# A change to a kernel

A Trainium2 kernel in Tile for eight cores. Each change is traced through the code before it is run; then its result is given, and at the end why.

## The inputs

From the reference program:

~~~python
kernel_name = 'mk_hybrid_d1_jaxref_r8_fc5d6f'
~~~

The reference program's inputs, by name, type and shape, before any split over the cores:

~~~text
L0_attn_a_x: bfloat16 [1, 2048, 128]
L0_attn_a_adaptive_scale: bfloat16 [16]
L0_attn_a_Wq: bfloat16 [1024, 128]
L0_attn_a_bq: bfloat16 [1024]
L0_attn_a_Wk: bfloat16 [1024, 128]
L0_attn_a_bk: bfloat16 [1024]
L0_attn_a_Wv: bfloat16 [1024, 128]
L0_attn_a_bv: bfloat16 [1024]
L0_attn_a_Wo: bfloat16 [128, 1024]
L0_attn_a_bo: bfloat16 [128]
L0_attn_a_gamma: bfloat16 [128]
L0_attn_a_beta: bfloat16 [128]
L0_attn_b_w_aq: bfloat16 [128, 8, 128]
L0_attn_b_w_ak: bfloat16 [128, 8, 128]
L0_attn_b_w_av: bfloat16 [128, 8, 128]
L0_attn_b_w_ao: bfloat16 [8, 128, 128]
L0_ffn_W1: bfloat16 [128, 512]
L0_ffn_b1: bfloat16 [512]
L0_ffn_W2: bfloat16 [512, 128]
L0_ffn_b2: bfloat16 [128]
~~~

## The kernel

This version passes the check below. Lines that stand in the diff are not repeated here, as marked.

~~~python
import math
import ml_dtypes
import numpy as np
import concourse.bass as bass
from concourse import masks, mybir
F32 = mybir.dt.float32
BF = mybir.dt.bfloat16
I32 = mybir.dt.int32
ACT = mybir.ActivationFunctionType
OP = mybir.AluOpType
AX = mybir.AxisListType
# ... lines 12 to 18 stand in the diff
RL_HI = math.exp(70.0)
NEG = -1e30
def input_shard_spec():
    eight = ("core_a", "core_b", "hbm")
    return {
        "L0_attn_a_Wq": (eight, None),
        "L0_attn_a_Wk": (eight, None),
        "L0_attn_a_Wv": (eight, None),
        "L0_attn_a_bq": (eight,),
        "L0_attn_a_adaptive_scale": (eight,),
        "L0_attn_b_w_aq": (None, eight, None),
        "L0_attn_b_w_ak": (None, eight, None),
        "L0_attn_b_w_av": (None, eight, None),
    }
def _rope_tables():
    half = 64
    f = np.power(10000.0, -np.arange(half, dtype=np.float64) / half)
    rad = np.arange(N, dtype=np.float64)[None, :] * f[:, None]
    c, s = np.cos(rad), np.sin(rad)
    return (
        np.concatenate([c, c], 0).astype(ml_dtypes.bfloat16),
# ... lines 40 to 45 stand in the diff
    x2 = g("L0_attn_a_x").rearrange("b n d -> (b n) d")
    out2 = out.rearrange("b n d -> (b n) d")
    cos_np, sin_np = _rope_tables()
    cos_d = nc.inline_tensor(cos_np, name="rope_cos")
    sin_d = nc.inline_tensor(sin_np, name="rope_sin")
    with (
        tc.sbuf_pool(name="cst", bufs=1) as cst,
        tc.sbuf_pool(name="big", bufs=1) as big,
        tc.sbuf_pool(name="wk", bufs=2) as wk,
        tc.sbuf_pool(name="pp", bufs=6) as pp,
        tc.psum_pool(name="ps", bufs=3) as ps,
    ):
        def s_ps():
            return ps.tile([128, 1024], F32, name="s_ps", tag="s", bufs=3)
        def m_ps(shape, dt):
            return ps.tile(shape, dt, name="m_ps", tag="m", bufs=1)
        def av_ps(shape):
            return ps.tile(shape, F32, name="av_ps", tag="av", bufs=1)
        nc.scalar.preload_act_table(ACT.Exp)
# ... lines 65 to 72 stand in the diff
        wv = cst.tile([128, 128], BF, name="wv")
        nc.scalar.dma_start(out=wkk[:], in_=g("L0_attn_a_Wk"))
        nc.scalar.dma_start(out=wq[:], in_=g("L0_attn_a_Wq"))
        nc.scalar.dma_start(out=wv[:], in_=g("L0_attn_a_Wv"))
        bq = cst.tile([128, 1], BF, name="bq")
        nc.scalar.dma_start(out=bq[:], in_=g("L0_attn_a_bq").unsqueeze(1))
        sc2 = cst.tile([128, 2], BF, name="sc2")
# ... lines 80 to 371 stand in the diff
        def gather(dst, src):
# ... lines 373 to 466 stand in the diff
~~~

## The check

Each version is built for the chip and then run in the instruction-level simulator with its race detector on. The run must end, and the outputs must be finite and agree with the reference within bounds. A version can fail by a data race, a semaphore race, a deadlock, NaN or inf, wrong values, a read of memory that it has not written, or a refusal by the build. The simulator fills memory that was never written with NaN and refuses most reads of bytes that still belong to an earlier tile. Tile gives a tile its slot at its first write; tiles of one tag take their slots in the order in which the code first writes them, while other ready work may be reordered; a deadlock over slots is found when the kernel is built. The race detector takes semaphore waits and drains, with what follows from them, as order. Queue order serves between TensorE's matmuls and transposes, except in the row-tile case below; on another engine it does not order a compute instruction's write after an earlier compute instruction's read, whatever the distance. It also counts as data races, when nothing orders them, two engines on one PSUM bank and 32-partition quadrant, reads included; two matmuls from different row tiles of one tiling mode into one bank and quadrant; and two Pool instructions in which different Q7 cores both read or both write the same 16 partitions, the cores being counted from each operand's start partition. A wait on an engine's compute instruction covers its earlier compute instructions. Most reads of SBUF or PSUM bytes last written under another tensor's name are refused, padding included.

## Change 1, to the kernel above

~~~diff
--- before.py
+++ after.py
@@ -12,7 +12,8 @@
 EPS = 1e-5
 N = 2048
 GROUPS = [list(range(8))]
-CHUNKS = [(0, 1024), (1024, 512), (1536, 512)]
+CHUNKS = [(0, 1024, 128, 1), (1024, 512, 64, 1), (1536, 256, 32, 1), (1792, 256, 128, 2)]
+LAST = len(CHUNKS) - 1
 SUB = 256
 SHIFT = 70.0
 RL_LO = math.exp(-80.0)
@@ -40,6 +41,10 @@
         np.concatenate([s, s], 0).astype(ml_dtypes.bfloat16),
     )
 def kernel(tc, ins, outs):
+    ET = mybir.EngineType
+    with tc.manual_schedule(engines={ET.PE, ET.Activation, ET.DVE, ET.Pool}):
+        _emit(tc, ins, outs)
+def _emit(tc, ins, outs):
     nc = tc.nc
     out = outs[0][:, :, :]
     g = lambda k: ins[k][tuple(slice(None) for _ in ins[k].shape)]
@@ -65,8 +70,8 @@
         xt = big.tile([128, 16, 128], BF, name="xt")
         for b in range(4):
             nc.sync.dma_start(
-                out=xt[:, 4 * b : 4 * b + 4, :],
-                in_=x2[512 * b : 512 * b + 512, :].rearrange("(p t) d -> p t d", t=4),
+                out=xt[:, 4 * b : 4 * b + 4, :].rearrange("p (k t) d -> p k t d", k=2),
+                in_=x2[512 * b : 512 * b + 512, :].rearrange("(k p t) d -> p k t d", k=2, t=2),
             )
         wq = cst.tile([128, 128], BF, name="wq")
         wkk = cst.tile([128, 128], BF, name="wkk")
@@ -80,292 +85,205 @@
         nc.scalar.dma_start(out=sc2[:], in_=g("L0_attn_a_adaptive_scale").unsqueeze(0).to_broadcast([128, 2]))
         ident = cst.tile([128, 128], BF, name="ident")
         masks.make_identity(nc, ident[:])
-        maskn = cst.tile([128, 128], BF, name="maskn")
-        nc.gpsimd.memset(maskn[:], 0.0)
-        nc.gpsimd.affine_select(out=maskn[:], in_=maskn[:], compare_op=OP.is_ge, fill=NEG, base=0, pattern=[[1, 128]], channel_multiplier=-1)
-        maskq = cst.tile([128, 128], BF, name="maskq")
-        nc.gpsimd.memset(maskq[:], 0.0)
-        nc.gpsimd.affine_select(out=maskq[:], in_=maskq[:], compare_op=OP.is_ge, fill=NEG, base=0, pattern=[[-1, 128]], channel_multiplier=1)
         half = cst.tile([128, 4], F32, name="half")
         nc.gpsimd.memset(half[:], -0.5)
-        phalf = cst.tile([128, 2], F32, name="phalf")
-        nc.gpsimd.memset(phalf[:], 0.5)
-        ones_f = cst.tile([128, 128], F32, name="ones_f")
-        nc.gpsimd.memset(ones_f[:], 1.0)
         ones_r = cst.tile([1, 128], BF, name="ones_r")
         nc.gpsimd.memset(ones_r[:], 1.0)
-        wo = cst.tile([128, 1024], BF, name="wo")
-        nc.sync.dma_start(out=wo[:], in_=g("L0_attn_a_Wo"))
-        bo = cst.tile([1, 128], BF, name="bo")
-        nc.sync.dma_start(out=bo[:], in_=g("L0_attn_a_bo").unsqueeze(0))
+        VA = big.tile([128, 16, 2, 65], BF, name="VA")
+        nc.gpsimd.memset(VA[:, :, :, 64:65], 1.0)
+        def load(name, shape, src, eng=nc.sync):
+            t = cst.tile(shape, BF, name=name)
+            eng.dma_start(out=t[:], in_=src)
+            return t
+        wo = load("wo", [128, 1024], g("L0_attn_a_Wo"))
+        bo = load("bo", [1, 128], g("L0_attn_a_bo").unsqueeze(0))
         bv = cst.tile([128, 8], BF, name="bv")
         with nc.allow_non_contiguous_dma(reason="1024 biases onto partitions, once"):
             nc.sync.dma_start(out=bv[:], in_=g("L0_attn_a_bv").rearrange("(s p) -> p s", p=128))
-        gam = cst.tile([128, 128], BF, name="gam")
-        nc.sync.dma_start(out=gam[:], in_=g("L0_attn_a_gamma").unsqueeze(0).to_broadcast([128, 128]))
-        bet = cst.tile([128, 128], BF, name="bet")
-        nc.sync.dma_start(out=bet[:], in_=g("L0_attn_a_beta").unsqueeze(0).to_broadcast([128, 128]))
-        w1 = cst.tile([128, 512], BF, name="w1")
-        nc.sync.dma_start(out=w1[:], in_=g("L0_ffn_W1"))
-        b1 = cst.tile([1, 512], BF, name="b1")
-        nc.sync.dma_start(out=b1[:], in_=g("L0_ffn_b1").unsqueeze(0))
-        w2 = cst.tile([128, 4, 128], BF, name="w2")
-        nc.sync.dma_start(out=w2[:], in_=g("L0_ffn_W2").rearrange("(i p) m -> p i m", p=128))
-        b2 = cst.tile([1, 128], BF, name="b2")
-        nc.sync.dma_start(out=b2[:], in_=g("L0_ffn_b2").unsqueeze(0))
-        waq = cst.tile([128, 128], BF, name="waq")
-        wak = cst.tile([128, 128], BF, name="wak")
-        wav = cst.tile([128, 128], BF, name="wav")
-        nc.sync.dma_start(out=waq[:], in_=g("L0_attn_b_w_aq").rearrange("m h d -> m (h d)"))
-        nc.sync.dma_start(out=wak[:], in_=g("L0_attn_b_w_ak").rearrange("m h d -> m (h d)"))
-        nc.sync.dma_start(out=wav[:], in_=g("L0_attn_b_w_av").rearrange("m h d -> m (h d)"))
-        wao = cst.tile([128, 8, 128], BF, name="wao")
-        nc.sync.dma_start(out=wao[:], in_=g("L0_attn_b_w_ao").rearrange("h d m -> d h m"))
-        cosT = big.tile([128, N], BF, name="cosT")
-        sinT = big.tile([128, N], BF, name="sinT")
-        nc.sync.dma_start(out=cosT[:], in_=cos_d[:, :])
-        nc.sync.dma_start(out=sinT[:], in_=sin_d[:, :])
         pid = nc.sync.partition_id()
         xo = []
-        for c, (t0, n) in enumerate(CHUNKS):
-            r = n // 8
-            t = cst.tile([128, 128], BF, name=f"xo{c}")
-            nc.sync.dma_start(out=t[:r, :], in_=x2[bass.ds(pid * r + t0, r), :])
+        for c, (t0, n, r, nt) in enumerate(CHUNKS):
+            t = cst.tile([128, nt, 128], BF, name=f"xo{c}")
+            if nt == 1:
+                nc.sync.dma_start(out=t[:r, 0, :], in_=x2[bass.ds(pid * r + t0, r), :])
+            else:
+                nc.sync.dma_start(out=t[:], in_=x2[t0 : t0 + n, :].rearrange("(j p) d -> p j d", p=128))
             xo.append(t)
-        def transpose_to(dst, src):
-            tp = m_ps([128, 128], BF)
-            nc.tensor.transpose(tp[:], src, ident[:])
-            nc.vector.tensor_copy(dst, tp[:])
+        gam = load("gam", [128, 128], g("L0_attn_a_gamma").unsqueeze(0).to_broadcast([128, 128]))
+        bet = load("bet", [128, 128], g("L0_attn_a_beta").unsqueeze(0).to_broadcast([128, 128]))
+        w1 = load("w1", [128, 512], g("L0_ffn_W1"))
+        b1 = load("b1", [1, 512], g("L0_ffn_b1").unsqueeze(0))
+        w2 = load("w2", [128, 4, 128], g("L0_ffn_W2").rearrange("(i p) m -> p i m", p=128))
+        b2 = load("b2", [1, 128], g("L0_ffn_b2").unsqueeze(0))
+        waq = load("waq", [128, 128], g("L0_attn_b_w_aq").rearrange("m h d -> m (h d)"))
+        wak = load("wak", [128, 128], g("L0_attn_b_w_ak").rearrange("m h d -> m (h d)"))
+        wav = load("wav", [128, 128], g("L0_attn_b_w_av").rearrange("m h d -> m (h d)"))
+        wao = load("wao", [128, 8, 128], g("L0_attn_b_w_ao").rearrange("h d m -> d h m"))
+        cosT = load("cosT", [128, N], cos_d[:, :])
+        sinT = load("sinT", [128, N], sin_d[:, :])
+        xn = big.tile([128, 16, 128], BF, name="xn")
+        xnT = big.tile([128, N], BF, name="xnT")
+        QT = big.tile([128, N], BF, name="QT")
+        KT = big.tile([128, N], BF, name="KT")
+        QB = big.tile([128, N], BF, name="QB")
+        KB = big.tile([128, N], BF, name="KB")
+        VB = big.tile([128, 16, 129], BF, name="VB")
+        zR = big.tile([128, N], BF, name="zR")
+        rlA = big.tile([128, 8, 4], F32, name="rlA")
+        rlB = big.tile([128, 8, 2], F32, name="rlB")
+        veA = big.tile([128, LAST + 2], F32, name="veA")
+        aT = [big.tile([128, c[1]], BF, name=f"aT{i}") for i, c in enumerate(CHUNKS)]
+        aR = [big.tile([128, 8, c[2] * c[3]], BF, name=f"aR{i}") for i, c in enumerate(CHUNKS)]
+        zT = [big.tile([128, c[2]], BF, name=f"zT{i}") for i, c in enumerate(CHUNKS)]
+        oT = [big.tile([128, c[1]], BF, name=f"oT{i}") for i, c in enumerate(CHUNKS)]
+        oR = [big.tile([128, 8, c[2] * c[3]], BF, name=f"oR{i}") for i, c in enumerate(CHUNKS)]
+        fS = [big.tile([128, c[3], 128], BF, name=f"fS{i}") for i, c in enumerate(CHUNKS)]
+        fR = [big.tile([128, 8, 128], BF, name=f"fR{i}") for i in range(LAST)]
+        xnO = [cst.tile([128, c[3], 128], F32, name=f"xnO{i}") for i, c in enumerate(CHUNKS)]
+        xbO = [cst.tile([128, c[3], 128], F32, name=f"xbO{i}") for i, c in enumerate(CHUNKS)]
+        x2O = [cst.tile([128, c[3], 128], F32, name=f"x2O{i}") for i, c in enumerate(CHUNKS)]
         wqT = cst.tile([128, 128], BF, name="wqT")
         wkT = cst.tile([128, 128], BF, name="wkT")
         wvT = cst.tile([128, 128], BF, name="wvT")
-        transpose_to(wkT[:], wkk[:])
-        transpose_to(wqT[:], wq[:])
-        transpose_to(wvT[:], wv[:])
+        wp = s_ps()
+        wpb = wp[:].bitcast(BF)
+        for i, w in enumerate((wkk, wq, wv)):
+            nc.tensor.transpose(wpb[:, 128 * i : 128 * i + 128], w[:], ident[:])
+        for i, d in enumerate((wkT, wqT, wvT)):
+            nc.scalar.copy(d[:], wpb[:, 128 * i : 128 * i + 128])
         asc8 = cst.tile([128, 1], F32, name="asc8")
-        nc.vector.tensor_scalar(asc8[0:64, :], sc2[0:64, 0:1], 0.125, None, op0=OP.mult)
-        nc.vector.tensor_scalar(asc8[64:128, :], sc2[64:128, 1:2], 0.125, None, op0=OP.mult)
         bqs = cst.tile([128, 1], F32, name="bqs")
-        nc.vector.tensor_tensor(bqs[:], bq[:], asc8[:], op=OP.mult)
         woT = cst.tile([128, 8, 128], BF, name="woT")
         brow = cst.tile([1, 128], BF, name="brow")
+        waqs = cst.tile([128, 128], BF, name="waqs")
+        waks = cst.tile([128, 128], BF, name="waks")
         def late_weights():
-            for i in range(8):
-                transpose_to(woT[:, i, :], wo[:, 128 * i : 128 * i + 128])
+            for k in range(2):
+                tp = m_ps([128, 4, 128], BF)
+                for i in range(4):
+                    j = 4 * k + i
+                    nc.tensor.transpose(tp[:, i, :], wo[:, 128 * j : 128 * j + 128], ident[:])
+                nc.vector.tensor_copy(woT[:, 4 * k : 4 * k + 4, :], tp[:])
+                yield
             bp = m_ps([1, 128], F32)
             for i in range(8):
                 nc.tensor.matmul(bp[:], bv[:, i : i + 1], woT[:, i, :], start=(i == 0), stop=(i == 7))
             nc.vector.tensor_tensor(brow[:], bp[:], bo[:], op=OP.add)
-        waqs = cst.tile([128, 128], BF, name="waqs")
-        waks = cst.tile([128, 128], BF, name="waks")
-        def rope_weights():
             for d, s in ((waqs, waq), (waks, wak)):
                 nc.gpsimd.tensor_scalar(d[:, 0:64], s[:, 64:128], -1.0, None, op0=OP.mult)
                 nc.gpsimd.tensor_copy(d[:, 64:128], s[:, 0:64])
-        xn = big.tile([128, 16, 128], BF, name="xn")
-        xnT = big.tile([128, N], BF, name="xnT")
-        QT = big.tile([128, N], BF, name="QT")
-        KT = big.tile([128, N], BF, name="KT")
-        VA = big.tile([128, 16, 2, 65], BF, name="VA")
-        nc.gpsimd.memset(VA[:, :, :, 64:65], 1.0)
-        def prep_block(b):
-            st = wk.tile([128, 4, 6], F32, name="st4")
+            nc.gpsimd.memset(VB[:, :, 128:129], 1.0)
+            nc.gpsimd.memset(veA[:], 0.0)
+            yield
+        ln_of = {}
+        def stats_block(b):
+            st = wk.tile([128, 4, 6], F32, name="st4", bufs=4)
             for t in range(4):
                 nc.vector.bn_stats(st[:, t, :], xt[:, 4 * b + t, :])
-            sm = wk.tile([128, 4], F32, name="sm4")
+            sm = wk.tile([128, 4], F32, name="sm4", bufs=4)
             df = wk.tile([128, 4], F32, name="df4")
             m2 = wk.tile([128, 4], F32, name="m24")
+            nc.vector.tensor_tensor(df[:], st[:, :, 1], st[:, :, 4], op=OP.subtract)
             nc.vector.tensor_tensor(m2[:], st[:, :, 2], st[:, :, 5], op=OP.add)
-            nc.vector.tensor_tensor(df[:], st[:, :, 1], st[:, :, 4], op=OP.subtract)
             nc.vector.tensor_tensor(sm[:], st[:, :, 1], st[:, :, 4], op=OP.add)
             nc.vector.tensor_tensor(df[:], df[:], df[:], op=OP.mult)
-            nc.vector.scalar_tensor_tensor(m2[:], df[:], 32.0, m2[:], op0=OP.mult, op1=OP.add)
             nc.vector.tensor_scalar(m2[:], m2[:], 1.0 / 128, EPS, op0=OP.mult, op1=OP.add)
             nc.vector.tensor_scalar(sm[:], sm[:], 0.5, None, op0=OP.mult)
-            rs = wk.tile([128, 4], F32, name="rs4")
+            nc.vector.scalar_tensor_tensor(m2[:], df[:], 0.25, m2[:], op0=OP.mult, op1=OP.add)
+            rs = wk.tile([128, 4], F32, name="rs4", bufs=4)
             nc.gpsimd.tensor_tensor(rs[:], m2[:], half[:], op=OP.pow)
+            ln_of[b] = (sm, rs)
+        def norm_block(b):
+            sm, rs = ln_of[b]
             for t in range(4):
-                nc.vector.tensor_scalar(xn[:, 4 * b + t, :], xt[:, 4 * b + t, :], sm[:, t : t + 1], rs[:, t : t + 1], op0=OP.subtract, op1=OP.mult)
+                eng = nc.vector if t < 3 else nc.gpsimd
+                eng.tensor_scalar(xn[:, 4 * b + t, :], xt[:, 4 * b + t, :], sm[:, t : t + 1], rs[:, t : t + 1], op0=OP.subtract, op1=OP.mult)
             blk = slice(512 * b, 512 * b + 512)
             tp = m_ps([128, 4, 128], BF)
             for t in range(4):
                 nc.tensor.transpose(tp[:, t, :], xn[:, 4 * b + t, :], ident[:])
             nc.scalar.copy(xnT[:, blk], tp[:].rearrange("p t f -> p (t f)"))
+        def q_evac(b, src):
+            nc.vector.tensor_scalar(QT[:, 512 * b : 512 * b + 512], src, asc8[:], bqs[:], op0=OP.mult, op1=OP.add)
+        def proj_block(b):
+            blk = slice(512 * b, 512 * b + 512)
             kq = s_ps()
             nc.tensor.matmul(kq[:, 0:512], wkT[:], xnT[:, blk], start=True, stop=True)
-            nc.tensor.matmul(kq[:, 512:1024], wqT[:], xnT[:, blk], start=True, stop=True)
+            if b == 0:
+                nc.tensor.matmul(kq[:, 512:1024], wqT[:], xnT[:, blk], start=True, stop=True)
             nc.scalar.copy(KT[:, blk], kq[:, 0:512])
-            nc.vector.tensor_scalar(QT[:, blk], kq[:, 512:1024], asc8[:], bqs[:], op0=OP.mult, op1=OP.add)
+            if b == 0:
+                q_evac(0, kq[:, 512:1024])
+        def v_block(b):
             vp = m_ps([128, 4, 2, 64], F32)
             for t in range(4):
                 nc.tensor.matmul(vp[:, t, :, :].rearrange("p h d -> p (h d)"), xnT[:, 512 * b + 128 * t : 512 * b + 128 * t + 128], wvT[:], start=True, stop=True)
             nc.vector.tensor_copy(VA[:, 4 * b : 4 * b + 4, :, 0:64], vp[:])
-        rlA = big.tile([128, 8, 4], F32, name="rlA")
-        rlB = big.tile([128, 8, 2], F32, name="rlB")
-        aT = [big.tile([128, n], BF, name=f"aT{c}") for c, (t0, n) in enumerate(CHUNKS)]
-        aR = [big.tile([128, 8, n // 8], BF, name=f"aR{c}") for c, (t0, n) in enumerate(CHUNKS)]
-        zT = [big.tile([128, n // 8], BF, name=f"zT{c}") for c, (t0, n) in enumerate(CHUNKS)]
-        zR = big.tile([128, N], BF, name="zR")
-        oT = [big.tile([128, n], BF, name=f"oT{c}") for c, (t0, n) in enumerate(CHUNKS)]
-        oR = [big.tile([128, 8, n // 8], BF, name=f"oR{c}") for c, (t0, n) in enumerate(CHUNKS)]
-        fS = [big.tile([128, 130], BF, name=f"fS{c}") for c in range(len(CHUNKS))]
-        fR = [big.tile([128, 8, 130], BF, name=f"fR{c}") for c in range(len(CHUNKS))]
-        def chunk_of(tok):
-            for c, (t0, n) in enumerate(CHUNKS):
-                if t0 <= tok < t0 + n:
-                    return c
-        def attn_a_group(s, grp, av, mT):
-            q0 = s * SUB
-            S = [s_ps(), s_ps()]
-            with tc.manual_schedule(engines={mybir.EngineType.PE}):
-                for kl in range(4):
-                    kt = 4 * grp + kl
-                    for h in range(2):
-                        hs = slice(64 * h, 64 * h + 64)
-                        o = S[h][:, kl * SUB : kl * SUB + SUB]
-                        nc.tensor.matmul(o, KT[hs, 128 * kt : 128 * kt + 128], QT[hs, q0 : q0 + SUB], start=True, stop=mT is None)
-                        if mT is not None:
-                            for j in range(2):
-                                r = h * 16 + 2 * s + j
-                                nc.tensor.matmul(o[:, 128 * j : 128 * j + 128], ident[0:32, r : r + 1].to_broadcast([32, 128]), mT[:], start=False, stop=True, skip_group_check=True)
-            for h in range(2):
-                P = pp.tile([128, 4, SUB], BF, name="pA", tag="p")
-                bias = -SHIFT if mT is None else 0.0
-                nc.scalar.activation(P[:].rearrange("p a b -> p (a b)"), S[h][:], ACT.Exp, bias=bias)
-                for kl in range(4):
-                    kt = 4 * grp + kl
-                    for j in range(2):
-                        nc.tensor.matmul(
-                            av[:, 2 * j + h, :], P[:, kl, 128 * j : 128 * j + 128], VA[:, kt, h, :],
-                            start=(kt == 0 and h == 0 and j == 0), stop=(kt == 15), skip_group_check=True,
-                        )
-        def attn_a_sub(s, mT=None, before=None):
-            av = av_ps([128, 4, 65])
-            for grp in range(4):
-                if before:
-                    before(grp)
-                attn_a_group(s, grp, av, mT)
-            nc.vector.reciprocal(rlA[:, s, :], av[:, :, 64])
-            at = wk.tile([128, 4, 64], BF, name="at")
-            nc.vector.tensor_tensor(at[:], av[:, :, 0:64], rlA[:, s, :].unsqueeze(2).to_broadcast([128, 4, 64]), op=OP.mult)
-            tp = m_ps([128, 2, 128], BF)
-            for j in range(2):
-                nc.tensor.transpose(tp[:, j, :], at[:, 2 * j : 2 * j + 2, :].rearrange("p a d -> p (a d)"), ident[:])
-            c = chunk_of(s * SUB)
-            l0 = (s // 2) * 512 - CHUNKS[c][0]
-            dst = aT[c][:, l0 : l0 + 512].rearrange("p (a t) -> p t a", t=4)
-            t0 = 2 * (s % 2)
-            nc.vector.tensor_copy(dst[:, t0 : t0 + 2, :], tp[:])
-        def pieces(s):
-            lst = [(kt, 0, 256) for kt in range(2 * s)]
-            lst += [(2 * s, 0, 256), (2 * s + 1, 128, 128)]
-            return lst
-        def attn_b_sub(s, mT=None):
-            q0 = s * SUB
-            av = av_ps([128, 2, 129])
-            lst = pieces(s)
-            first = True
-            while lst:
-                cur, lst = lst[:4], lst[4:]
-                S = s_ps()
-                w = 0
-                for kt, qo, n in cur:
-                    o = S[:, w : w + n]
-                    diag = kt >= 2 * s
-                    nc.tensor.matmul(o, KB[:, 128 * kt : 128 * kt + 128], QB[:, q0 + qo : q0 + qo + n], start=True, stop=not diag and mT is None, skip_group_check=True)
-                    if diag:
-                        nc.tensor.matmul(o[:, 0:128], ident[:], maskn[:], start=False, stop=mT is None, skip_group_check=True)
-                    if mT is not None:
-                        for j in range(n // 128):
-                            r = 2 * s + qo // 128 + j
-                            nc.tensor.matmul(o[:, 128 * j : 128 * j + 128], ident[0:16, r : r + 1].to_broadcast([16, 128]), mT[:], start=False, stop=True, skip_group_check=True)
-                    w += n
-                P = pp.tile([128, 1024], BF, name="pB", tag="p")
-                nc.scalar.activation(P[:, 0:w], S[:, 0:w], ACT.Exp, scale=1.0 / 128)
-                w = 0
-                for kt, qo, n in cur:
-                    for j in range(n // 128):
-                        qt = qo // 128 + j
-                        nc.tensor.matmul(av[:, qt, :], P[:, w : w + 128], VB[:, kt, :], start=first, stop=(kt == 2 * s + qt), skip_group_check=True)
-                        first = False
-                        w += 128
-            nc.vector.reciprocal(rlB[:, s, :], av[:, :, 128])
-            ot = wk.tile([128, 2, 128], BF, name="ot")
-            nc.vector.tensor_tensor(ot[:], av[:, :, 0:128], rlB[:, s, :].unsqueeze(2).to_broadcast([128, 2, 128]), op=OP.mult)
-            tp = m_ps([128, 2, 128], BF)
-            for j in range(2):
-                nc.tensor.transpose(tp[:, j, :], ot[:, j, :], ident[:])
-            c = chunk_of(q0)
-            l0 = q0 - CHUNKS[c][0]
-            nc.vector.tensor_copy(oT[c][:, l0 : l0 + 256], tp[:].rearrange("p a b -> p (a b)"))
-        def ln_rows(dst, src, r):
-            st = wk.tile([128, 6], F32, name="st")
-            mv = wk.tile([128, 2], F32, name="mv")
-            ve = wk.tile([128, 1], F32, name="ve")
-            rs = wk.tile([128, 1], F32, name="rs")
-            nc.vector.bn_stats(st[:r, :], src)
-            nc.vector.bn_aggr(mv[:r, :], st[:r, :])
-            nc.vector.tensor_scalar(ve[:r, :], mv[:r, 1:2], EPS, None, op0=OP.add)
-            nc.gpsimd.tensor_tensor(rs[:r, :], ve[:r, :], half[:r, 0:1], op=OP.pow)
-            nc.vector.tensor_scalar(dst, src, mv[:r, 0:1], rs[:r, :], op0=OP.subtract, op1=OP.mult)
-        def to_T(dst, src, r):
-            tp = m_ps([128, 128], BF)
-            nc.tensor.transpose(tp[:, :r], src, ident[:r, :r])
-            nc.vector.tensor_copy(dst, tp[:, :r])
-        def ffn(dst, src, r):
-            nx = wk.tile([128, 128], BF, name="nx")
-            ln_rows(nx[:r, :], src, r)
-            nxT = wk.tile([128, 128], BF, name="nxT")
-            to_T(nxT[:, :r], nx[:r, :], r)
-            hp = m_ps([128, 4, 128], F32)
+        def late_q(b):
+            qp = m_ps([128, 512], F32)
+            nc.tensor.matmul(qp[:], wqT[:], xnT[:, 512 * b : 512 * b + 512], start=True, stop=True)
+            q_evac(b, qp[:])
+            yield
+        def rstd(src, r, nt, keep=None):
+            st = wk.tile([128, nt, 6], F32, name=f"st{nt}")
+            mv = wk.tile([128, nt, 2], F32, name=f"mv{nt}", bufs=4)
+            for j in range(nt):
+                nc.vector.bn_stats(st[:r, j, :], src[:r, j, :])
+            for j in range(nt):
+                nc.vector.bn_aggr(mv[:r, j, :], st[:r, j, :])
+            ve = wk.tile([128, nt], F32, name=f"ve{nt}") if keep is None else keep
+            nc.vector.tensor_scalar(ve[:r, :], mv[:r, :, 1], EPS, None, op0=OP.add)
+            rs = wk.tile([128, nt], F32, name=f"rs{nt}", bufs=4)
+            nc.gpsimd.tensor_tensor(rs[:r, :], ve[:r, :], half[:r, 0:nt], op=OP.pow)
+            return mv, rs
+        def normalize(dst, src, ln, r, nt):
+            mv, rs = ln
+            for j in range(nt):
+                nc.vector.tensor_scalar(dst[:r, j, :], src[:r, j, :], mv[:r, j, 0:1], rs[:r, j : j + 1], op0=OP.subtract, op1=OP.mult)
+        def to_T(dst, src, r, nt):
+            tp = m_ps([128, nt * r], BF)
+            for j in range(nt):
+                nc.tensor.transpose(tp[:, r * j : r * j + r], src[:r, j, :], ident[:r, :r])
+            nc.vector.tensor_copy(dst, tp[:])
+        def rows(name, nt, dt=F32):
+            return wk.tile([128, nt, 128], dt, name=f"{name}{nt}")
+        def ffn(dst, src, ln, r, nt):
+            w = r * nt
+            nx = rows("nx", nt, BF)
+            normalize(nx, src, ln, r, nt)
+            nxT = wk.tile([128, 256], BF, name="nxT")
+            to_T(nxT[:, :w], nx, r, nt)
+            yield
+            hp = s_ps() if nt > 1 else m_ps([128, 512], F32)
             for i in range(4):
-                nc.tensor.matmul(hp[:, i, :r], b1[:, 128 * i : 128 * i + 128], ones_r[:, :r], start=True, stop=False, skip_group_check=True)
-                nc.tensor.matmul(hp[:, i, :r], w1[:, 128 * i : 128 * i + 128], nxT[:, :r], start=False, stop=True, skip_group_check=True)
-            hT = wk.tile([128, 4, 128], BF, name="hT")
-            nc.vector.tensor_scalar(hT[:, :, :r], hp[:, :, :r], 0.0, None, op0=OP.max)
-            fp = m_ps([128, 128], F32)
-            nc.tensor.matmul(fp[:r, :], ones_r[:, :r], b2[:], start=True, stop=False)
-            for i in range(4):
-                nc.tensor.matmul(fp[:r, :], hT[:, i, :r], w2[:, i, :], start=False, stop=(i == 3))
-            nc.vector.tensor_tensor(dst, fp[:r, :], src, op=OP.add)
-        xnO = [cst.tile([128, 128], F32, name=f"xnO{c}") for c in range(len(CHUNKS))]
-        xbO = [cst.tile([128, 128], F32, name=f"xbO{c}") for c in range(len(CHUNKS))]
-        x2O = [cst.tile([128, 128], F32, name=f"x2O{c}") for c in range(len(CHUNKS))]
+                o = hp[:, w * i : w * i + w]
+                for j in range(nt):
+                    nc.tensor.matmul(o[:, r * j : r * j + r], b1[:, 128 * i : 128 * i + 128], ones_r[:, :r], start=True, stop=False, skip_group_check=True)
+                    nc.tensor.matmul(o[:, r * j : r * j + r], w1[:, 128 * i : 128 * i + 128], nxT[:, r * j : r * j + r], start=False, stop=True, skip_group_check=True)
+            hT = wk.tile([128, 4, 256], BF, name="hT")
+            nc.vector.tensor_scalar(hT[:, :, :w], hp[:, 0 : 4 * w].rearrange("p (i w) -> p i w", i=4), 0.0, None, op0=OP.max)
+            yield
+            fp = m_ps([128, nt, 128], F32)
+            for j in range(nt):
+                nc.tensor.matmul(fp[:r, j, :], ones_r[:, :r], b2[:], start=True, stop=False, skip_group_check=True)
+                for i in range(4):
+                    nc.tensor.matmul(fp[:r, j, :], hT[:, i, r * j : r * j + r], w2[:, i, :], start=False, stop=(i == 3), skip_group_check=True)
+            nc.vector.tensor_tensor(dst[:r, :, :], fp[:r, :, :], src[:r, :, :], op=OP.add)
         def own_rows(c):
-            r = CHUNKS[c][1] // 8
-            ln_rows(xnO[c][:r, :], xo[c][:r, :], r)
-            nc.gpsimd.tensor_tensor(xbO[c][:r, :], xo[c][:r, :], bet[:r, :], op=OP.add)
-        def post_a(c):
-            r = CHUNKS[c][1] // 8
-            yp = m_ps([128, 128], F32)
-            nc.tensor.matmul(yp[:r, :], ones_r[:, :r], brow[:], start=True, stop=False)
-            for i in range(8):
-                nc.tensor.matmul(yp[:r, :], aR[c][:, i, :], woT[:, i, :], start=False, stop=(i == 7))
-            y = wk.tile([128, 128], F32, name="y")
-            nc.vector.tensor_tensor(y[:r, :], yp[:r, :], xnO[c][:r, :], op=OP.add)
-            t = wk.tile([128, 128], F32, name="t")
-            ln_rows(t[:r, :], y[:r, :], r)
-            nc.vector.tensor_tensor(t[:r, :], t[:r, :], gam[:r, :], op=OP.mult)
-            x1 = wk.tile([128, 128], F32, name="x1")
-            nc.vector.tensor_tensor(x1[:r, :], t[:r, :], xbO[c][:r, :], op=OP.add)
-            ffn(x2O[c][:r, :], x1[:r, :], r)
-            z = wk.tile([128, 128], BF, name="z")
-            ln_rows(z[:r, :], x2O[c][:r, :], r)
-            to_T(zT[c][:], z[:r, :], r)
-        def post_b(c, last):
-            r = CHUNKS[c][1] // 8
-            rp = m_ps([128, 128], F32)
-            for i in range(8):
-                nc.tensor.matmul(rp[:r, :], oR[c][:, i, :], wao[:, i, :], start=(i == 0), stop=(i == 7))
-            x3 = wk.tile([128, 128], F32, name="x3")
-            nc.vector.tensor_tensor(x3[:r, :], rp[:r, :], x2O[c][:r, :], op=OP.add)
-            ffn(fS[c][:r, 0:128], x3[:r, :], r)
-            if last is not None:
-                nc.vector.tensor_copy(fS[c][:r, 128:129], last[:r, :])
-            else:
-                nc.vector.memset(fS[c][:r, 128:129], 0.0)
-            nc.vector.memset(fS[c][:r, 129:130], 0.0)
-        def a2a(dst, src, r):
+            t0, n, r, nt = CHUNKS[c]
+            ln = rstd(xo[c], r, nt)
+            normalize(xnO[c], xo[c], ln, r, nt)
+            nc.gpsimd.tensor_tensor(xbO[c][:r, :, :], xo[c][:r, :, :], bet[:r, :].unsqueeze(1).to_broadcast([r, nt, 128]), op=OP.add)
+            yield
+        def mix(dst, res, recv, w, bias, r, nt):
+            p = m_ps([128, nt, 128], F32)
+            for j in range(nt):
+                if bias is not None:
+                    nc.tensor.matmul(p[:r, j, :], ones_r[:, :r], bias[:], start=True, stop=False, skip_group_check=True)
+                for i in range(8):
+                    nc.tensor.matmul(p[:r, j, :], recv[:, i, r * j : r * j + r], w[:, i, :], start=(i == 0 and bias is None), stop=(i == 7), skip_group_check=True)
+            nc.vector.tensor_tensor(dst[:r, :, :], p[:r, :, :], res[:r, :, :], op=OP.add)
+        def a2a(dst, src):
             with tc.collective(replica_groups=GROUPS, shared_outs=[dst], sems=1) as cc:
                 inc = cc.remote_dma_broadcast_einops(dst, src, remote_sem=cc.sems[0], rearrange="R p S f -> S p R f")
                 cc.wait_inc(cc.sems[0], inc, acquire=[dst])
@@ -373,94 +291,237 @@
             with tc.collective(replica_groups=GROUPS, shared_outs=[dst], sems=1) as cc:
                 inc = cc.remote_dma_broadcast_einops(dst, src, remote_sem=cc.sems[0], repeat="R p f -> S p R f")
                 cc.wait_inc(cc.sems[0], inc, acquire=[dst])
-        def a2a_a(c):
-            a2a(aR[c][:], aT[c][:].rearrange("p (s r) -> p s r", s=8), CHUNKS[c][1] // 8)
-        def a2a_b(c):
-            a2a(oR[c][:], oT[c][:].rearrange("p (s r) -> p s r", s=8), CHUNKS[c][1] // 8)
-        def gather_z(c):
-            t0, n = CHUNKS[c]
-            gather(zR[:, t0 : t0 + n].rearrange("p (s r) -> p s r", s=8), zT[c][:])
-        def gather_out(c):
-            t0, n = CHUNKS[c]
-            r = n // 8
-            gather(fR[c][:r, :, :], fS[c][:r, :])
-            nc.sync.dma_start(out=out2[t0 : t0 + n, :].rearrange("(s r) d -> r s d", s=8), in_=fR[c][:r, :, 0:128])
-        QB = big.tile([128, N], BF, name="QB")
-        KB = big.tile([128, N], BF, name="KB")
-        VB = big.tile([128, 16, 129], BF, name="VB")
-        nc.gpsimd.memset(VB[:, :, 128:129], 1.0)
-        def prep_b(c):
-            t0, n = CHUNKS[c]
-            for b0 in range(t0, t0 + n, 512):
-                blk = slice(b0, b0 + 512)
-                for dst, w, ws in ((KB, wak, waks), (QB, waq, waqs)):
-                    p = s_ps()
-                    nc.tensor.matmul(p[:, 0:512], w[:], zR[:, blk], start=True, stop=True)
-                    nc.tensor.matmul(p[:, 512:1024], ws[:], zR[:, blk], start=True, stop=True)
-                    t1 = wk.tile([128, 512], BF, name="t1")
-                    t2 = wk.tile([128, 512], BF, name="t2")
-                    nc.vector.tensor_tensor(t1[:], p[:, 0:512], cosT[:, blk], op=OP.mult)
-                    nc.vector.tensor_tensor(t2[:], p[:, 512:1024], sinT[:, blk], op=OP.mult)
-                    nc.vector.tensor_tensor(dst[:, blk], t1[:], t2[:], op=OP.add)
-                vp = s_ps()
-                for t in range(4):
-                    nc.tensor.matmul(vp[:, 128 * t : 128 * t + 128], zR[:, b0 + 128 * t : b0 + 128 * t + 128], wav[:], start=True, stop=True)
-                nc.vector.tensor_copy(VB[:, b0 // 128 : b0 // 128 + 4, 0:128], vp[:, 0:512].rearrange("p (t d) -> p t d", t=4))
-        def check():
-            cnt = wk.tile([128, 2], F32, name="cnt")
-            t1 = wk.tile([128, 48], F32, name="ck1")
-            for i, (rl, n) in enumerate(((rlA[:].rearrange("p a b -> p (a b)"), 32), (rlB[:].rearrange("p a b -> p (a b)"), 16))):
-                nc.vector.tensor_scalar(t1[:, 0:n], rl, RL_LO, None, op0=OP.is_ge)
-                nc.vector.scalar_tensor_tensor(t1[:, 0:n], rl, RL_HI, t1[:, 0:n], op0=OP.is_le, op1=OP.mult, accum_out=cnt[:, i : i + 1])
-            tot = m_ps([128, 2], F32)
-            nc.tensor.matmul(tot[:], ones_f[:], cnt[:], start=True, stop=True)
-            ts = wk.tile([128, 1], F32, name="ts")
-            nc.vector.reduce_sum(ts[:], tot[:], axis=AX.X)
-            bad = wk.tile([128, 1], F32, name="bad")
-            nc.vector.tensor_scalar(bad[:], ts[:], 128.0 * 48 - 0.5, None, op0=OP.is_lt)
-            return bad
-        head_done = []
-        def before0(grp):
-            prep_block(grp)
-        attn_a_sub(0, before=before0)
-        late_weights()
-        for c in range(len(CHUNKS)):
-            own_rows(c)
-        rope_weights()
-        attn_a_sub(1)
-        attn_a_sub(2)
-        attn_a_sub(3)
-        a2a_a(0)
-        attn_a_sub(4)
-        post_a(0)
-        gather_z(0)
-        attn_a_sub(5)
-        a2a_a(1)
-        prep_b(0)
-        attn_a_sub(6)
-        post_a(1)
-        gather_z(1)
-        attn_a_sub(7)
-        a2a_a(2)
-        prep_b(1)
-        attn_b_sub(0)
-        attn_b_sub(1)
-        attn_b_sub(2)
-        post_a(2)
-        gather_z(2)
-        attn_b_sub(3)
-        a2a_b(0)
-        attn_b_sub(4)
-        attn_b_sub(5)
-        a2a_b(1)
-        prep_b(2)
-        post_b(0, None)
-        gather_out(0)
-        attn_b_sub(6)
-        post_b(1, None)
-        gather_out(1)
-        attn_b_sub(7)
-        bad = check()
-        a2a_b(2)
-        post_b(2, bad)
-        gather_out(2)
+        def exchange(dst, src, c):
+            if c == LAST:
+                gather(dst[:], src[:])
+            else:
+                a2a(dst[:], src[:].rearrange("p (s r) -> p s r", s=8))
+        def chain_a(c):
+            t0, n, r, nt = CHUNKS[c]
+            exchange(aR[c], aT[c], c)
+            yield
+            yield
+            y = rows("y", nt)
+            mix(y, xnO[c], aR[c], woT, brow, r, nt)
+            ln = rstd(y, r, nt, keep=veA[:, c : c + nt])
+            yield
+            t = rows("t", nt)
+            normalize(t, y, ln, r, nt)
+            nc.vector.tensor_tensor(t[:r, :, :], t[:r, :, :], gam[:r, :].unsqueeze(1).to_broadcast([r, nt, 128]), op=OP.mult)
+            x1 = rows("x1", nt)
+            nc.vector.tensor_tensor(x1[:r, :, :], t[:r, :, :], xbO[c][:r, :, :], op=OP.add)
+            ln = rstd(x1, r, nt)
+            yield
+            yield from ffn(x2O[c], x1, ln, r, nt)
+            ln = rstd(x2O[c], r, nt)
+            yield
+            z = rows("z", nt, BF)
+            normalize(z, x2O[c], ln, r, nt)
+            if c == LAST:
+                to_T(zR[:, t0 : t0 + n], z, r, nt)
+            else:
+                to_T(zT[c][:], z, r, nt)
+                gather(zR[:, t0 : t0 + n].rearrange("p (s r) -> p s r", s=8), zT[c][:])
+                yield
+            yield
+            for b0 in range(t0, t0 + n, 256):
+                yield from prep_b(b0)
+        def prep_b(b0):
+            blk = slice(b0, b0 + 256)
+            for dst, w, ws in ((QB, waq, waqs), (KB, wak, waks)):
+                p = m_ps([128, 2, 256], F32)
+                nc.tensor.matmul(p[:, 0, :], w[:], zR[:, blk], start=True, stop=True)
+                nc.tensor.matmul(p[:, 1, :], ws[:], zR[:, blk], start=True, stop=True)
+                t1 = wk.tile([128, 256], BF, name="t1")
+                t2 = wk.tile([128, 256], BF, name="t2")
+                nc.vector.tensor_tensor(t1[:], p[:, 0, :], cosT[:, blk], op=OP.mult)
+                nc.vector.tensor_tensor(t2[:], p[:, 1, :], sinT[:, blk], op=OP.mult)
+                nc.vector.tensor_tensor(dst[:, blk], t1[:], t2[:], op=OP.add)
+                yield
+            vp = m_ps([128, 2, 128], F32)
+            for t in range(2):
+                nc.tensor.matmul(vp[:, t, :], zR[:, b0 + 128 * t : b0 + 128 * t + 128], wav[:], start=True, stop=True)
+            nc.vector.tensor_copy(VB[:, b0 // 128 : b0 // 128 + 2, 0:128], vp[:])
+            yield
+        def chain_b(c):
+            t0, n, r, nt = CHUNKS[c]
+            exchange(oR[c], oT[c], c)
+            yield
+            yield
+            x3 = rows("x3", nt)
+            mix(x3, x2O[c], oR[c], wao, None, r, nt)
+            ln = rstd(x3, r, nt)
+            yield
+            yield from ffn(fS[c], x3, ln, r, nt)
+            if c == LAST:
+                nc.sync.dma_start(out=out2[t0 : t0 + n, :].rearrange("(j p) d -> p j d", p=128), in_=fS[c][:])
+            else:
+                gather(fR[c][:r, :, :], fS[c][:r, 0, :])
+                nc.sync.dma_start(out=out2[t0 : t0 + n, :].rearrange("(s r) d -> r s d", s=8), in_=fR[c][:r, :, :])
+        def chunk_of(tok):
+            for c, (t0, n, r, nt) in enumerate(CHUNKS):
+                if t0 <= tok < t0 + n:
+                    return c
+        av_now = {}
+        class UnitA:
+            def __init__(self, s, grp):
+                self.s, self.grp, self.last = s, grp, grp == 3
+                self.n = 2
+            def scores(self):
+                q0 = self.s * SUB
+                self.S = [s_ps(), s_ps()]
+                for kl in range(4):
+                    kt = 4 * self.grp + kl
+                    for h in range(2):
+                        hs = slice(64 * h, 64 * h + 64)
+                        nc.tensor.matmul(self.S[h][:, kl * SUB : kl * SUB + SUB], KT[hs, 128 * kt : 128 * kt + 128], QT[hs, q0 : q0 + SUB], start=True, stop=True)
+            def exps(self):
+                self.P = []
+                for h in range(2):
+                    P = pp.tile([128, 4, SUB], BF, name="pA", tag="p")
+                    nc.scalar.activation(P[:].rearrange("p a b -> p (a b)"), self.S[h][:], ACT.Exp, bias=-SHIFT)
+                    self.P.append(P)
+            def values(self, h):
+                if self.grp == 0 and h == 0:
+                    av_now["a"] = av_ps([128, 4, 65])
+                av = av_now["a"]
+                for kl in range(4):
+                    kt = 4 * self.grp + kl
+                    for j in range(2):
+                        nc.tensor.matmul(av[:, 2 * j + h, :], self.P[h][:, kl, 128 * j : 128 * j + 128], VA[:, kt, h, :],
+                                         start=(kt == 0 and h == 0 and j == 0), stop=(kt == 15), skip_group_check=True)
+            def finish(self):
+                s, av = self.s, av_now["a"]
+                nc.vector.reciprocal(rlA[:, s, :], av[:, :, 64])
+                at = wk.tile([128, 4, 64], BF, name="at")
+                nc.vector.tensor_tensor(at[:], av[:, :, 0:64], rlA[:, s, :].unsqueeze(2).to_broadcast([128, 4, 64]), op=OP.mult)
+                yield
+                tp = m_ps([128, 2, 128], BF)
+                for j in range(2):
+                    nc.tensor.transpose(tp[:, j, :], at[:, 2 * j : 2 * j + 2, :].rearrange("p a d -> p (a d)"), ident[:])
+                c = chunk_of(s * SUB)
+                l0 = s * SUB - CHUNKS[c][0]
+                nc.vector.tensor_copy(aT[c][:, l0 : l0 + SUB].rearrange("p (a t) -> p t a", t=2), tp[:])
+        class UnitB:
+            def __init__(self, s, cur, first, last):
+                self.s, self.cur, self.first, self.last = s, cur, first, last
+                self.n = 1
+            def scores(self):
+                s, q0 = self.s, self.s * SUB
+                self.S = s_ps()
+                w = 0
+                for kt, qo, n in self.cur:
+                    o = self.S[:, w : w + n]
+                    diag = kt >= 2 * s
+                    nc.tensor.matmul(o, KB[:, 128 * kt : 128 * kt + 128], QB[:, q0 + qo : q0 + qo + n], start=True, stop=not diag, skip_group_check=True)
+                    if diag:
+                        nc.tensor.matmul(o[:, 0:128], ident[:], maskn[:], start=False, stop=True, skip_group_check=True)
+                    w += n
+                self.w = w
+            def exps(self):
+                self.P = pp.tile([128, 1024], BF, name="pB", tag="p")
+                nc.scalar.activation(self.P[:, 0 : self.w], self.S[:, 0 : self.w], ACT.Exp, scale=1.0 / 128)
+            def values(self, h):
+                if self.first:
+                    av_now["b"] = av_ps([128, 2, 129])
+                av, first, w = av_now["b"], self.first, 0
+                for kt, qo, n in self.cur:
+                    for j in range(n // 128):
+                        qt = qo // 128 + j
+                        nc.tensor.matmul(av[:, qt, :], self.P[:, w : w + 128], VB[:, kt, :], start=first, stop=(kt == 2 * self.s + qt), skip_group_check=True)
+                        first = False
+                        w += 128
+            def finish(self):
+                s, av = self.s, av_now["b"]
+                nc.vector.reciprocal(rlB[:, s, :], av[:, :, 128])
+                ot = wk.tile([128, 2, 128], BF, name="ot")
+                nc.vector.tensor_tensor(ot[:], av[:, :, 0:128], rlB[:, s, :].unsqueeze(2).to_broadcast([128, 2, 128]), op=OP.mult)
+                yield
+                tp = m_ps([128, 2, 128], BF)
+                for j in range(2):
+                    nc.tensor.transpose(tp[:, j, :], ot[:, j, :], ident[:])
+                c = chunk_of(s * SUB)
+                l0 = s * SUB - CHUNKS[c][0]
+                nc.vector.tensor_copy(oT[c][:, l0 : l0 + SUB], tp[:].rearrange("p a b -> p (a b)"))
+        def units_b(s):
+            lst = [(kt, 0, 256) for kt in range(2 * s)] + [(2 * s, 0, 256), (2 * s + 1, 128, 128)]
+            groups = [lst[i : i + 4] for i in range(0, len(lst), 4)]
+            return [UnitB(s, cur, i == 0, i == len(groups) - 1) for i, cur in enumerate(groups)]
+        maskn = cst.tile([128, 128], BF, name="maskn")
+        tasks = []
+        done = set()
+        def step(k=1):
+            for _ in range(k):
+                while tasks:
+                    key, gen = tasks[0]
+                    try:
+                        next(gen)
+                        break
+                    except StopIteration:
+                        tasks.pop(0)
+                        done.add(key)
+        def drain(key):
+            while any(k == key for k, _ in tasks):
+                step()
+        fins = []
+        def flush():
+            while fins:
+                fins.pop(0)()
+        def finish_unit(unit, kind):
+            gen = unit.finish()
+            next(gen)
+            def rest():
+                for _ in gen:
+                    pass
+                c = chunk_of(unit.s * SUB)
+                if (unit.s + 1) * SUB == CHUNKS[c][0] + CHUNKS[c][1]:
+                    tasks.append(((kind, c), (chain_a if kind == "a" else chain_b)(c)))
+            fins.append(rest)
+        stats_block(0)
+        nc.vector.tensor_scalar(asc8[0:64, :], sc2[0:64, 0:1], 0.125, None, op0=OP.mult)
+        nc.vector.tensor_scalar(asc8[64:128, :], sc2[64:128, 1:2], 0.125, None, op0=OP.mult)
+        nc.vector.tensor_tensor(bqs[:], bq[:], asc8[:], op=OP.mult)
+        stats_block(1)
+        norm_block(0)
+        proj_block(0)
+        seq = [UnitA(s, grp) for s in range(8) for grp in range(4)]
+        nA = len(seq)
+        for s in range(8):
+            seq += units_b(s)
+        seq[0].scores()
+        for u, unit in enumerate(seq):
+            unit.exps()
+            nxt = seq[u + 1] if u + 1 < len(seq) else None
+            if u < 3:
+                if u + 2 < 4:
+                    stats_block(u + 2)
+                norm_block(u + 1)
+                proj_block(u + 1)
+            if nxt is not None:
+                if isinstance(nxt, UnitB):
+                    flush()
+                    drain(("a", chunk_of(nxt.s * SUB)))
+                nxt.scores()
+            if u < 4:
+                v_block(u)
+            for h in range(unit.n):
+                if u >= 4:
+                    if fins:
+                        fins.pop(0)()
+                    else:
+                        step(1 if u < nA - 4 else 2)
+                unit.values(h)
+            if unit.last:
+                kind = "a" if u < nA else "b"
+                finish_unit(unit, kind)
+            if u == 3:
+                nc.gpsimd.memset(maskn[:], 0.0)
+                nc.gpsimd.affine_select(out=maskn[:], in_=maskn[:], compare_op=OP.is_ge, fill=NEG, base=0, pattern=[[1, 128]], channel_multiplier=-1)
+                for b in range(1, 4):
+                    tasks.append((("q", b), late_q(b)))
+                tasks.append((("w", 0), late_weights()))
+                for c in range(LAST + 1):
+                    tasks.append((("o", c), own_rows(c)))
+        flush()
+        while tasks:
+            step()
~~~

### Trace

1. Hunks in order.
- `CHUNKS` becomes four tuples `(t0, n, r, nt)`, and `LAST = 3`.
- `kernel` wraps `_emit` in `manual_schedule` over PE, Activation, DVE and Pool.
- `xt` loads change the token-to-partition layout.
- Constants are loaded through `load`. `maskq`, `phalf` and `ones_f` go, and `maskn` moves late.
- `xo`, `xnO`, `xbO`, `x2O` and `fS` gain an `nt` dimension.
- Weight transposes go through a bitcast `s` tile.
- LayerNorm, projection, chains and attention become units and generators. Tags `s` (3), `m` (1) and `av` (1) remain. `check()` and column 128 of `fS` go.
- The driver interleaves units with `step()`.

2. Chunks. The ranges are 0..1023, 1024..1535, 1536..1791 and 1792..2047. For the first three n/8 is 128, 64 and 32, equal to `r`. For the last, 128·2 = 256. Own rows are `pid * r + t0`, which matches the `(s r)` split in `exchange`. For `LAST`, `gather` broadcasts the whole 256 columns, `aR[3]` is [128, 8, 256], and `xo` is read `(j p) d -> p j d`, matching columns `r*j : r*j+r`. These agree.

3. Token layout. `(k p t)` with k=2, t=2 puts token 512b+256k+2p+t in `xt[p, 4b+2k+t]`. Sub s uses tiles 2s and 2s+1, so query column 128j+p is token 256s+2p+j. `aT[c][:, l0 : l0 + SUB].rearrange("p (a t) -> p t a", t=2)` sends `tp[:, j, a]` to l0+2a+j. Token order is restored. Part A has no causal mask and K and V share the key permutation, so key order does not matter. Part B reads `zR`, which is in token order, so `maskn` remains valid there.

4. Variance. It was (m2 + 32·df²)/128 + EPS; it is now m2/128 + EPS + 0.25·df². Identical, and `rs` follows with `half` = -0.5.

5. Are keys and queries written before use? `seq[0].scores()` follows `proj_block(0)`. For u=0, `proj_block(1)` precedes scores of (0, grp 1), which needs kt 4..7, exactly block 1. At u=2 block 3 precedes grp 3. `v_block(u)` precedes `values`, and at u=3 block 3 is written.
QT block 0 serves s=0 and 1. Block 1 is needed by scores of `seq[8]`, emitted at u=7. At u=4, h=0 pops the fin of s=0 and h=1 steps q1. At u=5 the first step exhausts q1 and runs q2; the second runs q3. All three are ahead of u=7.

6. Are the late weights ready? Tasks are FIFO: q1..q3, w, o0..o3. Chain a0 is queued when the fin of s=3 pops at u=16. Everything ahead needs 3 + 3 + 4 productive steps, and in any case runs first by FIFO. So `woT`, `brow`, `waqs`, `veA`, `VB[..., 128]` and `xnO` precede `mix`.
`veA` has 5 columns; c=3 takes 3:5, so it stays in bounds.

7. B units. At u=31 `flush()` and `drain(("a", 0))` run before the first B scores. a0 is in the queue from u=16. The fin of s=7 does not exist yet; it is pushed after `values` at u=31 and popped at u=32, queuing a3. `drain` for chunk 3 comes only before s=7, so a3 is present. Sub 4 touches kt up to 9, i.e. tokens to 1279, covered by a1. Could a drain miss its key and leave KB unwritten? a1 is queued after s=5 (popped at u=24) and a2 after s=6, so no.

8. Slots under fixed order. `s`: unit u holds two, scores(u+1) wants two of three. `unit.exps()` comes first in the code, so the second slot waits on an ACT instruction already issued. With `kq`, before the loop (b=0) and at u<3, its ACT copy and, for b=0, DVE evacuation are issued inside `proj_block`, before the next scores. `hp = s_ps()` for `nt > 1` occurs only in chunk 3, among B units with one `s` tile each or, in `chain_b`, after the last unit, and is evacuated before its `yield`.
`m`: is any tile held across a `yield`? `late_q`, `late_weights`, `to_T`, `ffn`, `mix`, `prep_b` and the second half of `finish` each read their tile before yielding. No cycle.
`av`: `finish_unit` calls `next(gen)` at once, so reciprocal and multiply are issued before the next `av_ps` is written. Closed likewise.

9. Could the collectives hang under in-order engines? All cores run the same order, with `a2a` ahead of `mix` in each. The internals of `tc.collective` are not printed; nothing shown places a dependency backwards in the program. Each collective has a fresh destination tile or a disjoint range of `zR`.

10. Name collisions. `rows("t", 1)` is named `t1` and `rows("t", 2)` is `t2`, the same names as the rope temporaries. They share a tag sized to the larger, 512 or 1024 bytes. Chains run one at a time, and `t` is last read in forming `x1`, before `prep_b` writes. Each read covers only bytes written under its own tile. Harmless.
`ln` tiles `mv`, `rs` have four slots, `sm4` and `rs4` four for four blocks.

11. PSUM rules. `av` A: start only at kt=0, h=0, j=0; later groups use disjoint columns and overwrite where bits are clear, the idiom the Trainium skill's PSUM page gives. Steps between h=0 and h=1 write bank `m` or `s`, not `av`. In `ffn` and `mix` each group closes before the next start clears the bank, and the skill says only bits, not data, are cleared. Score matmuls of the two row tiles go to `S[0]` and `S[1]`, separate two-bank tiles. When a slot passes from h=0 to h=1 an Exp and the release lie between. `kq` halves read by ACT and DVE lie in different banks. `tp` for r=32 is one transpose with `ident[:32, :32]`, even width, so the 2-byte pair writes stay aligned. Banks: 3·2 + 1 + 1 = 8.

12. New operands. Pool `tensor_scalar` reads SBUF only, all at partition 0, so the Q7 core split agrees. `wp[:].bitcast(BF)` is an access of the same tile: three 256-byte transposes in its first bank, read by `nc.scalar.copy`. Pool has no PSUM operand in `late_weights` or `own_rows`. `hp[:, 0:4*w]` is 1024 columns for w=256 and 512 for w=128, in size.
SBUF growth: `aR` and `oR` go from 4 to 7.5 KiB each, the rest is small; far from 208 KiB.

13. Removed `check()`: it only fed column 128 of `fS`, which the output DMA's `0:128` slice did not store. `fS` is now 128 wide, and `fR[c][:r, :, :]` covers only written bytes.

14. Weighing. No fault was found. The riskiest new access is the deferred QT read for s=2, closed by `tasks.append((("q", b), late_q(b)))` stepping at u=4, ahead of u=7. Remaining doubt lies in builder handling of the bitcast and of collectives under a manual Pool order. The forecast is that the version will pass.

Verdict before the run: it passes the check (chance of passing: 77 in 100).

### Result

The version passed the check.

## Why change 1 passed

A near version deadlocked:

~~~text
concourse.bass_interp.DeadlockException: Deadlock detected!
Tile ot_1936 (needed by I-1937, InstTensorTensor from kernel.py::438) is waiting for a slot of tag 'ot' (without tag= or offset=, a tile's tag is its name) of pool 'wk' (bufs=2); all of that tag's slots are held by ot_1845, ot_1887.
Tile av_ps_1955 (needed by I-1956, InstMatmult from kernel.py::431) is waiting for a slot of tag 'av' of pool 'ps' (bufs=1); all of that tag's slots are held by av_ps_1904.
If the tiles on a line above must be live at the same time, raise bufs= for their tag or give some of them another tag.
[cut]
~~~

From that version to this one:

~~~diff
--- before.py
+++ after.py
@@ -464,9 +464,18 @@
             while any(k == key for k, _ in tasks):
                 step()
-        def finish_then(unit, kind):
-            yield from unit.finish()
-            c = chunk_of(unit.s * SUB)
-            if (unit.s + 1) * SUB == CHUNKS[c][0] + CHUNKS[c][1]:
-                yield from (chain_a if kind == "a" else chain_b)(c)
+        fins = []
+        def flush():
+            while fins:
+                fins.pop(0)()
+        def finish_unit(unit, kind):
+            gen = unit.finish()
+            next(gen)
+            def rest():
+                for _ in gen:
+                    pass
+                c = chunk_of(unit.s * SUB)
+                if (unit.s + 1) * SUB == CHUNKS[c][0] + CHUNKS[c][1]:
+                    tasks.append(((kind, c), (chain_a if kind == "a" else chain_b)(c)))
+            fins.append(rest)
         stats_block(0)
         nc.vector.tensor_scalar(asc8[0:64, :], sc2[0:64, 0:1], 0.125, None, op0=OP.mult)
@@ -480,5 +489,4 @@
         for s in range(8):
             seq += units_b(s)
-        fins = []
         seq[0].scores()
         for u, unit in enumerate(seq):
@@ -492,4 +500,5 @@
             if nxt is not None:
                 if isinstance(nxt, UnitB):
+                    flush()
                     drain(("a", chunk_of(nxt.s * SUB)))
                 nxt.scores()
@@ -505,8 +514,5 @@
             if unit.last:
                 kind = "a" if u < nA else "b"
-                gen = finish_then(unit, kind)
-                next(gen)
-                c = chunk_of(unit.s * SUB)
-                tasks.append(((kind, c), gen))
+                finish_unit(unit, kind)
             if u == 3:
                 nc.gpsimd.memset(maskn[:], 0.0)
@@ -517,4 +523,5 @@
                 for c in range(LAST + 1):
                     tasks.append((("o", c), own_rows(c)))
+        flush()
         while tasks:
             step()
~~~

The easiest place to break is `finish`, which leaves a tile live across its `yield`: `at` or `ot`, from pool `wk` with `bufs=2`, written on DVE and released only by the transposes after the yield.

Here `finish_unit` parks that second half with `fins.append(rest)`. It runs before another `finish` starts: `flush()` precedes every B unit's scores, and `fins.pop(0)()` precedes values otherwise. At most one parked half exists, so two slots suffice.

The near version ran `next(gen)` and appended `gen` to `tasks`, a FIFO, so the transposes sat behind whole chains. Three sub-blocks (likely consecutive early B ones) could reach the multiply first. The message shows this: `ot_1936` waits while `ot_1845` and `ot_1887` hold both slots.

The `av` line closes the cycle. The matmul I-1956 waits for `av_ps_1904`, likely read by the blocked I-1937, and the freeing transposes likely come later on PE.

The deciding rule: under a fixed engine order an instruction that waits for a slot holds up everything written after it on its engine, so if the work that would free the slot lies there, the wait never ends; a deadlock over slots is found when the kernel is built, as the section "The check" says.

On a chip. No chip run of this version is shown, and a pass in the simulator leaves that open.

The trace in hindsight. The deciding one was step 8, but it closed only tags `s`, `m` and `av`. Its question "is any tile held across a `yield`?" was put to `m` alone, while `at` and `ot` are among the tiles that are held so. Steps 5, 6 and 7 did place `fins` pops at u=4, u=16, u=24 and u=32, each one unit after its `finish`; that pattern, kept for every sub-block, bounds the held tiles to one, though that conclusion was not drawn. Recounted and right: 7.5 KiB for `aR`, 8 banks, 5 columns of `veA`, ten productive steps before a0. Step 9 rested on the internals of `tc.collective`, which are not printed. The pass settles its doubt and the bitcast doubt for this simulator only.

To carry over. When generators interleave kernel work under a fixed engine order, list each tile live across a `yield` and count how many suspended copies can exist before the releasing half is emitted, against that tag's `bufs`.
